# A change to a kernel

A Trainium2 kernel in raw Bass. Each change is traced through the code before it is run; then its result is given, and at the end why.

## The inputs

From the reference program:

~~~python
kernel_name = 'mk_xattn_ffn_d1_seqx_r4_1ac5d1'
~~~

The reference program's inputs, by name, type and shape:

~~~text
x: float32 [8, 256, 512]
ctx_2048: float32 [8, 256, 512]
_lenS2: int32 [8]
L0_xattn_w_q: float32 [512, 512]
L0_xattn_b_q: float32 [512]
L0_xattn_w_k: float32 [512, 512]
L0_xattn_b_k: float32 [512]
L0_xattn_w_v: float32 [512, 512]
L0_xattn_b_v: float32 [512]
L0_xattn_w_k_img: float32 [512, 512]
L0_xattn_b_k_img: float32 [512]
L0_xattn_w_v_img: float32 [512, 512]
L0_xattn_b_v_img: float32 [512]
L0_xattn_w_o: float32 [512, 512]
L0_xattn_b_o: float32 [512]
L0_xattn_g_q: float32 [512]
L0_xattn_g_k: float32 [512]
L0_xattn_g_k_img: float32 [512]
L0_ffn_router_weight: float32 [8, 512]
L0_ffn_router_bias: float32 [8]
L0_ffn_gate_up_proj: float32 [8, 512, 1024]
L0_ffn_gate_up_proj_bias: float32 [8, 1024]
L0_ffn_down_proj: float32 [8, 512, 512]
L0_ffn_down_proj_bias: float32 [8, 512]
~~~

## The kernel

This version passes the check below. Parts that the changes do not touch are left out, as marked.

~~~python
from collections import defaultdict
from contextlib import ExitStack
import numpy as np
import concourse.bass as bass
from concourse import mybir
F32 = mybir.dt.float32
F32R = mybir.dt.float32r
BF16 = mybir.dt.bfloat16
U32 = mybir.dt.uint32
I32 = mybir.dt.int32
ALU = mybir.AluOpType
ACT = mybir.ActivationFunctionType
AX = mybir.AxisListType.X
B = 8
S = 256
D = 512
NH = 16
HD = 32
C = 4
# ... lines 20 to 23 left out
SCALE = 1.0 / float(np.sqrt(np.float32(HD)))
ALPHA = 1.702
LIMIT = 7.0
NT = 24
BIG = 15
# ... lines 29 to 39 left out
BI = before({"B": 1, "S": 0})
SI = before({"B": 0, "S": 1})
RI = before({"B": 2, "S": 1})
UI = before({"B": 4, "S": 2})
def rows(i):
# ... lines 45 to 50 left out
EX = {
# ... lines 52 to 64 left out
    "C": {
# ... lines 66 to 70 left out
        "G.add": 116,
# ... lines 72 to 84 left out
TURNS = [use for *_, use in sorted([(step(i, "turn"), 0, r, ("x", i, r)) for i in range(NT) for r in rows(i)]
                                   + [(step(i, "act"), 1, 0, ("s", i, 0)) for i in range(NT) if KIND[i] == "S"])]
PERIOD = 100
AT = {
# ... lines 89 to 95 stand in the diff
    "V.place": 168, "V.weigh": 161, "V.base0": 188, "V.base1": 202, "A.ctx": -42, "A.xh0": -31, "A.xh1": -10,
    "A.sq_k0": -4, "A.sq_q0": 2, "A.sq_k1": 17, "A.sq_q1": 24, "A.nk0": -3, "A.nk1": 20, "A.hk0": 16, "A.hq0": 32,
    "A.hk1": 33, "A.hq1": 36, "A.v0": 37, "A.v1": 55, "A.m0": 55, "A.m1": 68, "A.m2": 93, "A.m3": 109, "A.exp0": 66,
    "A.exp1": 73, "A.exp2": 93, "A.exp3": 110, "A.oh0": 86, "A.oh1": 108, "A.oh2": 118, "A.oh3": 118, "A.r0": 138,
    "A.r1": 152, "A.gap": 166, "A.scores": 182, "G.ctx": -14, "G.xroot": -37, "G.root_k0": -13, "G.root_q0": -11,
    "G.root_k1": 5, "G.root_q1": 35, "G.ol0": 84, "G.ol1": 106, "G.ol2": 107, "G.ol3": 133, "G.root2_0": 148,
# ... lines 102 to 108 stand in the diff
FIRST = min(list(AT.values()) + list(ONCE.values()))
LAST = max(AT.values()) + PERIOD * (B - 1) + 1
# ... lines 111 to 117 stand in the diff
USES = {k: sorted((AT[n] + PERIOD * b, i, n, b) for i, n in enumerate(BANK) if BANK[n] == k and n != "fold" for b in range(B)) for k in (4, 5, 6, 7)}
USES[7] = sorted(USES[7] + [(ONCE["fold"], list(BANK).index("fold"), "fold", 0)])
LOGITS = [(n, b) for _, _, n, b in sorted((AT[n] + PERIOD * b, n[4], n, b) for n in AT if n[:4] in ("peak", "prob") for b in range(B))]
PLACE = {(n, b): i for k in USES for i, (_, _, n, b) in enumerate(USES[k])}
def count(k, engine, n):
    return sum((name in BY_ACT) == (engine == "act") for _, _, name, _ in USES[k][:n])
# ... lines 124 to 127 left out
    def wait_ge(self, semaphore, n):
        if n > self.past.get(id(semaphore), 0):
            self.engine.wait_ge(semaphore, n)
            self.past[id(semaphore)] = n
class Own:
# ... lines 133 to 136 left out
    def done(self, instruction):
        instruction.then_inc(self.semaphore, 1)
        self.n += 1
    def wait(self):
        self.program.wait_ge(self.semaphore, self.n)
def program(nc, x, ctxT, wqkvo, bias, bvT, bd3, rwT, wga, wgb, wd, cst, sel4, cm, gb2, out):
    hs = nc.dram_tensor("hs", (DUMP + 1, RW), F32, kind="Internal").ap()
    with ExitStack() as top:
        named = {}
        def S_(name):
            if name not in named:
                named[name] = top.enter_context(nc.semaphore(name))
            return named[name]
        def sb(ctx, name, shape, dt=F32, side=None):
            return ctx.enter_context(nc.sbuf_tensor(name, shape, dt, side=side))
        quad = top.enter_context(nc.psum_tensor("quad", [128, 4, 512], F32))
        bank = [quad[:, j, :] for j in range(4)] + [top.enter_context(nc.psum_tensor(f"bank{i}", [128, 512], F32))[:] for i in range(4, 8)]
        def emptied(name, b):
            k, i = BANK[name], PLACE[name, b]
            engine = "act" if name in BY_ACT else "dve"
            return S_(f"bank{k}_{engine}"), count(k, engine, i + 1)
        def bank_free(P, name, b):
            i = PLACE[name, b]
            if i:
                P.wait_ge(*emptied(*USES[BANK[name]][i - 1][2:]))
        def quad_free(P, name, b):
            i = LOGITS.index((name, b))
            if i:
                last, b0 = LOGITS[i - 1]
                P.wait_ge(S_("peak_out") if last[:4] == "peak" else S_("prob"), 4 * b0 + int(last[4]) + 1)
# ... lines 167 to 172 left out
        onef = sb(top, "onef", [128, 32])
# ... lines 174 to 181 left out
        NL = cmt[0:24, 57:58]
        NL2 = cmt[0:2, 58:59]
# ... lines 184 to 206 left out
        gr = sb(top, "gr", [128, NT, 2])
# ... lines 208 to 214 stand in the diff
        ctx = ExitStack()
        WH = [sb(ctx, f"wh{i}", [128, C * D], F32R) for i in range(3)]
# ... lines 217 to 223 left out
        hn = sb(ctx, "hn", [128, D])
# ... lines 225 to 231 stand in the diff
        st6 = sb(ctx, "st6", [128, 2, 6])
# ... lines 233 to 235 left out
        pf = [sb(ctx, f"pf{i}", [128, D]) for i in range(3)]
        sqj = [sb(ctx, f"sqj{i}", [128, D], BF16) for i in range(2)]
        ss = [sb(ctx, f"ss{i}", [128, 1]) for i in range(4)]
# ... lines 239 to 245 stand in the diff
        rec = sb(ctx, "rec", [128, S])
        of = [sb(ctx, f"of{i}", [128, S]) for i in range(2)]
        oh_ = sb(ctx, "oh", [128, C, S], F32R)
        ol_ = sb(ctx, "ol", [128, C, S], F32R)
        ms = [sb(ctx, f"ms{i}", [128, 1]) for i in range(4)]
# ... lines 251 to 257 stand in the diff
        rsB = [sb(ctx, f"rsb{i}", [128, 1]) for i in range(2)]
# ... lines 259 to 275 left out
        s3t = sb(ctx, "s3t", [24, 256], F32R)
        ctx.close()
        wraw = [pt[i][:].rearrange("p j n -> p (j n)") for i in range(2)]
        gkr = xb[1][:, 0, :]
        bvr = xb[1][:, 1, :]
# ... lines 281 to 294 stand in the diff
        raw = [sb(top, f"raw{i}", [128, DW]) for i in range(3)]
# ... lines 296 to 315 left out
        def xs_loads(i):
            return 16 * sum(len(rows(j)) for j in range(i % 2, i + 1, 2))
        def over_weights(P):
            P.wait_ge(S_("proj"), 6 * B)
            P.wait_ge(S_("ln_out"), 2 * B)
            P.wait_ge(S_("d_blank"), 32 * B)
        def over_attention(P):
            over_weights(P)
            P.wait_ge(S_("o_proj"), 2 * B)
        def over(P):
# ... lines 326 to 329 left out
            for t in range(2):
                P.wait_ge(S_(f"d_ob{t}"), 32 * B // 2)
# ... lines 332 to 343 stand in the diff
                    done = e.transpose(o[:, k * 128:(k + 1) * 128], src[:, k * 128:(k + 1) * 128], ident[:])
# ... lines 345 to 350 left out
            def project(b, i):
                name = UNITS[i]
                t = int(name[1])
                if name[0] == "q":
                    lh = [hth[:, c, t * 128:(t + 1) * 128] for c in range(C)]
                    ll = [htl[:, c, t * 128:(t + 1) * 128] for c in range(C)]
                    P.wait_ge(*emptied("x1", b))
                else:
                    lh = [cth[:, c * S + t * 128:c * S + (t + 1) * 128] for c in range(C)]
                    ll = [ctl[:, c * S + t * 128:c * S + (t + 1) * 128] for c in range(C)]
# ... lines 361 to 363 left out
                o = bank[BANK[name]]
                for c in range(C):
                    P.wait_ge(S_("w_lo"), C * w + c + 1)
# ... lines 367 to 380 stand in the diff
                kh, qh = (kqh[i][b % 2] for i in range(2))
                kl, ql = (kql[i][b % 2] for i in range(2))
                P.wait_ge(*emptied("hq1", b))
# ... lines 384 to 395 left out
            def probs(b, g):
                kh, qh = (kqh[i][b % 2] for i in range(2))
                kl, ql = (kql[i][b % 2] for i in range(2))
                P.wait_ge(*emptied(f"m{g}", b))
                P.wait_ge(S_("sel_set"), 1)
                quad_free(P, f"prob{g}", b)
# ... lines 402 to 411 left out
            def values(b, g):
                v = 4 * b + g
                P.wait_ge(S_("prob"), v + 1)
                P.wait_ge(*emptied("v0", b))
# ... lines 416 to 428 stand in the diff
                P.wait_ge(S_("d_bv"), 16)
                bank_free(P, "fold", 0)
# ... lines 431 to 433 left out
            def out_project(b, t):
                lh = [oh_[:, c, t * 128:(t + 1) * 128] for c in range(C)]
                ll = [ol_[:, c, t * 128:(t + 1) * 128] for c in range(C)]
                rh = [WH[3][:, c * D:(c + 1) * D] for c in range(C)]
# ... lines 438 to 448 stand in the diff
                turn(bank[6], hr[t], 4).then_inc(S_("r_turned"), 1)
            def router(b):
                for t in range(2):
                    P.wait_ge(*emptied(f"r{t}", b))
                P.wait_ge(S_("d_rw"), 16)
                bank_free(P, "router", b)
                for t in range(2):
                    for c in range(C):
                        done = e.matmul(bank[BANK["router"]][:, t * 8:t * 8 + 8], h2t[t][:, c * 128:(c + 1) * 128],
                                        rw[:, c * NE:(c + 1) * NE], start=c == 0, stop=c == C - 1)
                done.then_inc(S_("logits"), 1)
            def rank(b):
                r = bank[BANK["rank"]]
# ... lines 462 to 464 left out
                bank_free(P, "rank", b)
# ... lines 466 to 470 left out
            def turn_scores(b):
                P.wait_ge(S_("score3"), b + 1)
                bank_free(P, "scores", b)
                for t in range(2):
                    done = e.transpose(bank[BANK["scores"]][0:24, t * 128:(t + 1) * 128], sc3[:, t, :, :].rearrange("p a e -> p (a e)"), ident[:])
                done.then_inc(S_("sc_turned"), 1)
            def add_bias(b, t):
# ... lines 478 to 484 stand in the diff
                        turn_norm(b, t)
                for i in range(6):
                    for b in at(s, UNITS[i]):
                        project(b, i)
                for i in range(4):
                    for b in at(s, "h" + UNITS[i]):
                        turn_head(b, i)
                for g in range(4):
# ... lines 493 to 496 left out
                    for b in at(s, f"prob{g}"):
# ... lines 498 to 500 left out
                if s == ONCE["fold"]:
# ... lines 502 to 529 left out
            def bank_of_tile(i, u):
# ... lines 531 to 534 left out
                P.wait_ge(S_("prob"), 4 * B)
# ... lines 536 to 540 left out
            def gate_up(i, m):
                p = i % 2
                k = bank_of_tile(i, m)
                for h in range(2):
                    o = k[:, h * 256:(h + 1) * 256]
                    for c in range(C):
                        off = (c % 2) * 1024 + h * 512 + m * 128
                        lh = wh[p][:, c // 2, off:off + 128]
                        ll = wl[p][:, c // 2, off:off + 128]
# ... lines 550 to 553 left out
            def gates_or_ups(i, h):
                p = i % 2
                o = bank_of_tile(i, h)
                for c in range(C):
                    off = (c % 2) * 1024 + h * 512
                    rh = wh[p][:, c // 2, off:off + 512]
                    rl = wl[p][:, c // 2, off:off + 512]
# ... lines 561 to 564 left out
                P.wait_ge(S_("gbt"), 1)
                e.matmul(o, oh16[SI[i] % 2][32:48, :], gbt[:, h * 512:(h + 1) * 512], start=False, stop=True).then_inc(S_("gate_up"), 1)
# ... lines 567 to 569 left out
            def down(i, r):
                p = i % 2
                n = RI[i] + r
                lh = [ah[p][:, c, r * 128:(r + 1) * 128] for c in range(C)]
                ll = [al[p][:, c, r * 128:(r + 1) * 128] for c in range(C)]
                rh = [wh[p][:, 2, c * D:(c + 1) * D] for c in range(C)]
                rl = [wl[p][:, 2, c * D:(c + 1) * D] for c in range(C)]
# ... lines 577 to 583 left out
                three(bank[6 + n % 2], lh, ll, rh, rl).then_inc(S_("down"), 1)
# ... lines 585 to 598 left out
        def vector(e):
# ... lines 600 to 602 left out
            e.memset(onef[:], 1.0).then_inc(S_("onef_set"), 1)
            e.memset(half[:], -0.5).then_inc(S_("half_set"), 1)
            own.done(e.memset(mx[:], 0.0))
            def norm_stats(b):
# ... lines 607 to 610 left out
                own.wait()
                own.done(e.bn_aggr(mv[:, 0, :], st6[:, 0, :]))
                e.bn_aggr(mv[:, 1, :], st6[:, 1, :]).then_inc(S_("ln_var"), 1)
            def norm(b, t):
                P.wait_ge(S_("ln_root"), b + 1)
                P.wait_ge(S_("n_turned"), 2 * b + t)
                own.wait()
                e.tensor_scalar(hn[:], xt[:, t, :], mv[:, t, 0:1], rs[:, t:t + 1], ALU.subtract, ALU.mult).then_inc(S_("ln_out"), 1)
            def norm_low(b, t):
                P.wait_ge(S_("n_hi"), 2 * b + t + 1)
                e.tensor_tensor(htl[:, :, t * 128:(t + 1) * 128], bank[6].rearrange("p (c n) -> p c n", c=4),
                                hth[:, :, t * 128:(t + 1) * 128].bitcast(F32), ALU.subtract).then_inc(emptied(f"x{t}", b)[0], 1)
            def weight_low(w):
                for c in range(C):
# ... lines 625 to 640 stand in the diff
                P.wait_ge(S_("d_tri"), 16)
                e.tensor_copy(tri[:], trir).then_inc(S_("tri_set"), 1)
                P.wait_ge(S_("d_gg"), 16)
                P.wait_ge(S_("d_gk"), 16)
                e.tensor_tensor(gg[:], gg[:], gkr, ALU.mult).then_inc(S_("gg_set"), 1)
            def more_constants():
                own.done(e.tensor_copy(run[:], EBASE))
                for k, v in ((0, 128.0), (9, 0.0)):
                    own.done(e.memset(vb[:, k:k + 1], v))
# ... lines 650 to 669 stand in the diff
                    own.done(e.tensor_copy(gbt[:, h * D:(h + 1) * D], gbr[h]))
                own.wait()
                for h in range(2):
                    i = e.scalar_tensor_tensor(out=gbt[:, h * D:(h + 1) * D], in0=gbt[:, h * D:(h + 1) * D].bitcast(F32), scalar=NLG, in1=gbr[h],
                                               op0=ALU.mult, op1=ALU.add)
                    if h == 0:
                        own.done(i)
                i.then_inc(S_("gbt"), 1)
            def normalise(b, i):
                u = 4 * b + i
# ... lines 680 to 688 stand in the diff
                P.wait_ge(S_("logit"), 4 * (b - 1))
                e.tensor_tensor(kql[i % 2][b % 2][:, :, t * 128:(t + 1) * 128], bank[6].rearrange("p (c n) -> p c n", c=4),
                                kqh[i % 2][b % 2][:, :, t * 128:(t + 1) * 128].bitcast(F32), ALU.subtract
                                ).then_inc(emptied("h" + UNITS[i], b)[0], 1)
            def reduce_peak(b, g):
                n = 4 * b + g
                P.wait_ge(S_("peak"), n + 1)
                P.wait_ge(S_("m_turned"), n)
# ... lines 697 to 702 stand in the diff
                own.done(e.transpose(den[:], bank[7][:, 256:512]))
                own.wait()
                own.done(e.reciprocal(r8[:], den[:].rearrange("p (k n) -> p k n", n=32)[:, :, 0]))
                own.wait()
                own.done(e.tensor_copy(den[:].rearrange("p (k n) -> p k n", n=32), r8[:].unsqueeze(2).to_broadcast([128, 8, 32])))
                own.wait()
                own.done(e.transpose(rec[:], den[:]))
                own.wait()
                P.wait_ge(S_("o_lo"), v - 1)
                e.tensor_tensor(of[v % 2][:], bank[7][:, 0:256], rec[:], ALU.mult).then_inc(emptied(f"val{g}", b)[0], 1)
# ... lines 713 to 719 stand in the diff
                own.wait()
                P.wait_ge(S_("hr"), n - 1)
                e.bn_aggr(mvB[t][:], st6B[:]).then_inc(S_("var2"), 1)
            def norm_rows(b, t):
                n = 2 * b + t
# ... lines 725 to 731 stand in the diff
                e.tensor_scalar(hr[t][:, 0:512], xb[b % 2][:, t, :], mvB[t][:, 0:1], rsB[t][:, 0:1], ALU.subtract, ALU.mult).then_inc(S_("hr"), 1)
            def choose(b):
                P.wait_ge(S_("logits"), b + 1)
                P.wait_ge(S_("d_cm"), 16)
                e.tensor_tensor(lg[:].rearrange("p t e -> p (t e)"), bank[BANK["router"]][:, 0:16], RB, ALU.add).then_inc(emptied("router", b)[0], 1)
                P.wait_ge(*emptied("router", b))
                for t in range(2):
                    own.done(e.max(m8[:, t, :], lg[:, t, :]))
                own.wait()
# ... lines 741 to 744 left out
                own.wait()
                own.done(e.tensor_copy(ixf[:], ix[:]))
                own.wait()
                own.done(e.tensor_tensor(oht[:], IOTA, ixf[:, :, 0:2].unsqueeze(3).to_broadcast([128, 2, 2, NE]), ALU.is_equal))
                own.wait()
                P.wait_ge(S_("ranked"), b)
                e.tensor_tensor(M[:], oht[:, :, 0, :], oht[:, :, 1, :], ALU.add).then_inc(S_("picked"), 1)
            def weigh(b):
                P.wait_ge(S_("gap_exp"), b + 1)
                own.done(e.tensor_scalar(se[:], ee[:], 1.0, None, ALU.add))
                own.wait()
                own.done(e.reciprocal(wa[:], se[:]))
                own.wait()
# ... lines 758 to 760 left out
                own.wait()
                for t in range(2):
                    P.wait_ge(S_(f"d_sc{t}"), 32 * b)
                    own.done(e.tensor_copy(hr[t][:, 520:521], TOK[:, 2 * b + t:2 * b + t + 1]))
                    own.wait()
                    e.scalar_tensor_tensor(out=hr[t][:, 512:520], in0=oht[:, t, 1, :], scalar=wb[:, t:t + 1],
                                           in1=tmp8[:, t, :], op0=ALU.mult, op1=ALU.add).then_inc(S_("weighed"), 1)
# ... lines 768 to 771 left out
                own.wait()
# ... lines 773 to 778 left out
            def place(b):
                P.wait_ge(S_("ranked"), b + 1)
                own.done(e.tensor_tensor(pos[:], bank[BANK["rank"]][:, 0:16].rearrange("p (t e) -> p t e", t=2),
                                         run[:].unsqueeze(1).to_broadcast([128, 2, NE]), ALU.add))
                own.wait()
                e.tensor_tensor(run[:], bank[BANK["rank"]][:, 16:24], run[:], ALU.add).then_inc(emptied("rank", b)[0], 1)
                own.done(e.tensor_tensor(pr[:], oht[:], pos[:].unsqueeze(2).to_broadcast([128, 2, 2, NE]), ALU.mult))
                own.wait()
                own.done(e.tensor_reduce(sl[:], pr[:].rearrange("p t j e -> p (t j) e"), AX, ALU.add))
                own.wait()
# ... lines 789 to 791 left out
                P.wait_ge(*emptied("rank", b))
            def add_base(b, t):
                P.wait_ge(S_("biased"), 2 * b + t + 1)
                e.tensor_tensor(xb[b % 2][:, t, :], bank[BANK[f"bias{t}"]], xb[b % 2][:, t, :], ALU.add).then_inc(emptied(f"bias{t}", b)[0], 1)
            def chain(instruction):
                own.done(instruction)
                own.wait()
            def tiles():
                P.wait_ge(*emptied("rank", B - 1))
# ... lines 801 to 806 left out
                own.wait()
# ... lines 808 to 857 left out
            for s in range(FIRST, LAST):
# ... lines 859 to 866 stand in the diff
                    bias_table()
                if s == ONCE["V.more"]:
                    more_constants()
                for b in at(s, "V.stats"):
                    norm_stats(b)
                for t in range(2):
                    for b in at(s, f"V.hn{t}"):
# ... lines 874 to 879 stand in the diff
                for i in range(4):
                    for b in at(s, "V.l" + UNITS[i]):
                        head_low(b, i)
# ... lines 883 to 888 stand in the diff
                    for b in at(s, f"V.res{t}"):
# ... lines 890 to 900 left out
                for part in range(3):
                    if s == ONCE[f"V.e{part}"]:
# ... lines 903 to 906 left out
            def x_low(i):
# ... lines 908 to 916 left out
                e.tensor_tensor(pw[:, 0:n, :], xs[p][:, 0:n, 512:520], ohE[:, i, :].unsqueeze(1).to_broadcast([128, n, NE]),
                                ALU.mult).then_inc(S_("pw"), 1)
# ... lines 919 to 926 left out
                e.tensor_reduce(ww[i % 3][:, 0:n], pw[:, 0:n, :], AX, ALU.add).then_inc(S_("ww"), 1)
                P.wait_ge(S_("ww"), i + 1)
            def gate(i, m):
# ... lines 930 to 935 left out
                e.tensor_scalar(ga[q][:], bank[u % 4][:, 0:256], gb[i % 2][:, m:m + 1], LIMIT, ALU.add, ALU.min).then_inc(S_("gate_in"), 1)
            def activate(n):
# ... lines 938 to 944 left out
                e.tensor_tensor(sg[q][:], up[q][:], sg[q][:], ALU.mult).then_inc(S_("glu"), 1)
# ... lines 946 to 955 left out
            def ups(i):
# ... lines 957 to 962 left out
                e.tensor_tensor(sgs[:], gus[:, 1, :], sgs[:], ALU.mult).then_inc(S_("s_act"), 1)
# ... lines 964 to 990 left out
        def scalar(e):
            P = Program(e)
            def norm_high(b, t):
                P.wait_ge(S_("n_turned"), 2 * b + t + 1)
                P.wait_ge(S_("proj"), 6 * (b - 1) + 4)
                e.activation(hth[:, :, t * 128:(t + 1) * 128], bank[6].rearrange("p (c n) -> p c n", c=4), ACT.Copy).then_inc(S_("n_hi"), 1)
            def weight_high(w):
                for c in range(C):
                    P.wait_ge(S_(f"d_w{w}" if w else f"d_w0{c}"), 16)
                    p = slice(c * D, (c + 1) * D)
                    e.activation(WH[w][:, p], wraw[w % 2][:, p], ACT.Copy).then_inc(S_("w_hi"), 1)
            def context_high(b):
                P.wait_ge(S_("d_c"), 16 * (b + 1))
# ... lines 1004 to 1019 stand in the diff
                P.wait_ge(S_("logit"), 4 * (b - 1))
                e.activation(kqh[i % 2][b % 2][:, :, t * 128:(t + 1) * 128], bank[6].rearrange("p (c n) -> p c n", c=4),
# ... lines 1022 to 1029 stand in the diff
                e.activation(nm[g % 2][:], bank[6][:, 0:256], ACT.Copy).then_inc(emptied(f"m{g}", b)[0], 1)
            def probs(b, g):
                v = 4 * b + g
                P.wait_ge(S_("logit"), v + 1)
                P.wait_ge(S_("value"), v - 1)
                P.wait_ge(S_("w_lo"), 16)
                P.wait_ge(S_("bv_wo"), 1)
                e.activation(pt[v % 2][:].rearrange("p j n -> p (j n)"), quad[:].rearrange("p j n -> p (j n)"), ACT.Exp,
                             scale=SCALE).then_inc(S_("prob"), 1)
            def out_high(b, g):
# ... lines 1040 to 1046 stand in the diff
                P.wait_ge(S_("logits"), b)
                e.activation(h2t[t][:], bank[6], ACT.Copy).then_inc(emptied(f"r{t}", b)[0], 1)
            def split_high(i, part):
                p = i % 2
                P.wait_ge(S_(f"d_raw{part}") if i else S_(f"d_first{part}"), 16 * max(i, 1))
                P.wait_ge(*((S_("gate_up"), UI[max(i - 1, 0)]) if part < 2 else (S_("down"), RI[max(i - 1, 0)])))
# ... lines 1053 to 1056 left out
                e.activation(wh[p][:, part, :], raw[part][:, 0:GW], ACT.Copy).then_inc(S_(f"e_hi{part}"), 1)
            for s in range(FIRST, LAST):
                for w in range(4):
                    if s == ONCE[f"A.w{w}"]:
                        weight_high(w)
                for b in at(s, "A.ctx"):
                    context_high(b)
                for t in range(2):
                    for b in at(s, f"A.xh{t}"):
                        norm_high(b, t)
                for i in range(4):
                    for b in at(s, "A.sq_" + UNITS[i]):
# ... lines 1069 to 1094 left out
                for b in at(s, "A.scores"):
                    P.wait_ge(S_("sc_turned"), b + 1)
                    P.wait_ge(S_("biased"), 2 * b)
                    e.activation(s3t[:], bank[BANK["scores"]][0:24, 0:256], ACT.Copy).then_inc(emptied("scores", b)[0], 1)
            def x_high(i):
                p = i % 2
                for r in rows(i):
# ... lines 1102 to 1104 left out
                    e.activation(xh[p][:, :, r * 128:(r + 1) * 128], bank[k].rearrange("p (c n) -> p c n", c=4),
                                 ACT.Copy).then_inc(S_("x_hi"), 1)
            def up_and_sigmoid(i, m):
# ... lines 1108 to 1112 left out
                e.activation(up[q][:], bank[u % 4][:, 256:512], ACT.Identity, bias=gb[i % 2][:, 4 + m:5 + m]).then_inc(S_("up_in"), 1)
                P.wait_ge(S_("act_lo"), n - 2)
                e.activation(sg[q][:], ga[q][:], ACT.Sigmoid, scale=ALPHA).then_inc(S_("sigm"), 1)
            def act_high(n):
# ... lines 1117 to 1120 left out
                e.activation(ah[i % 2][:, m, :], sg[n % 3][:], ACT.Copy).then_inc(S_("act_hi"), 1)
            def sigmoid(i):
                P.wait_ge(S_("gate_in"), UI[i] + 1)
                P.wait_ge(S_("s_turned"), SI[i])
                e.activation(sgs[:], gus[:, 0, :], ACT.Sigmoid, scale=ALPHA).then_inc(S_("s_sigm"), 1)
            def turned_high(i):
# ... lines 1127 to 1130 left out
                e.activation(ah[p][:, :, 0:128], bank[k].rearrange("p (c n) -> p c n", c=4), ACT.Copy).then_inc(S_("s_hi"), 1)
            def scale_rows(i, r):
# ... lines 1133 to 1136 left out
                e.activation(ys[n % 2][:], bank[6 + n % 2], ACT.Copy, scale=ww[i % 3][:, r:r + 1]).then_inc(S_("scaled"), 1)
# ... lines 1138 to 1156 left out
        def gpsimd(e):
# ... lines 1158 to 1160 left out
            own.wait()
            e.memset(dump[:, 520:521], float(SKIP)).then_inc(S_("dump_set"), 1)
            P.wait_ge(S_("half_set"), 1)
            def root(dst, var, tmp, eps, exponent, sem):
                own.done(e.tensor_scalar(tmp, var, eps, None, ALU.add))
                own.wait()
                e.tensor_tensor(dst, tmp, exponent, ALU.pow).then_inc(sem, 1)
            def context_low(b):
                P.wait_ge(S_("ctx_hi"), b + 1)
                P.wait_ge(S_("proj"), 6 * b)
                e.tensor_tensor(ctl[:], cr[:], cth[:].bitcast(F32), ALU.subtract).then_inc(S_("ctx_lo"), 1)
            for s in range(FIRST, LAST):
# ... lines 1173 to 1177 left out
                    root(rs[:], mv[:, :, 1], ve[:], LN_EPS, half[:], S_("ln_root"))
                for i in range(4):
# ... lines 1180 to 1186 stand in the diff
                        v = 4 * b + g
                        P.wait_ge(S_("o_hi"), v + 1)
                        P.wait_ge(S_("o_proj"), 2 * b)
                        e.tensor_tensor(ol_[:, g, :], of[v % 2][:], oh_[:, g, :].bitcast(F32), ALU.subtract).then_inc(S_("o_lo"), 1)
# ... lines 1191 to 1194 left out
                for b in at(s, "G.slots"):
# ... lines 1196 to 1198 left out
                    for t in range(2):
                        P.wait_ge(S_("hr"), 2 * b + t + 1)
                        for j in range(2):
                            n = 2 * t + j
                            e.indirect_dma_start(
                                hs, bass.IndirectOffsetOnAxis(ap=si[b % 2][:, n:n + 1], axis=0), hr[t][:], None).then_inc(S_(f"d_sc{t}"), 16)
# ... lines 1205 to 1222 left out
            def add_rows(i):
# ... lines 1224 to 1228 left out
                for r in rows(i):
                    n = RI[i] + r
                    P.wait_ge(S_("scaled"), n + 1)
                    e.indirect_dma_start(
                        out, bass.IndirectOffsetOnAxis(ap=ti[:, 2 * i + r:2 * i + r + 1], axis=0), ys[n % 2][:], None,
                        bounds_check=T - 1, oob_is_err=False, compute_op=ALU.add).then_inc(S_(f"d_add{n % 2}"), 16)
            for s in range(EFIRST, ELAST):
# ... lines 1236 to 1241 left out
                for i in tile_at(s, "G.add"):
                    add_rows(i)
        def sync(e):
# ... lines 1245 to 1255 left out
            def load_residual(b):
                P.wait_ge(S_(f"d_ob{b % 2}"), 32 * (b // 2))
# ... lines 1258 to 1264 stand in the diff
            for c in range(C):
# ... lines 1266 to 1278 stand in the diff
            load_x(1)
            load_weight(3)
            e.dma_start(bvr, bvT).then_inc(S_("d_bv"), 16)
            e.dma_start(bdr, bd3).then_inc(S_("d_bd"), 16)
# ... lines 1283 to 1287 left out
            for s in range(FIRST, LAST):
# ... lines 1289 to 1292 left out
                for b in at(s, "S.blank"):
                    P.wait_ge(S_("w_hi"), 4)
                    for t in range(2):
                        r0 = b * S + t * 128
                        e.dma_start(hs[0:DUMP, :].rearrange("(e n) w -> e n w", e=NE)[:, r0:r0 + 128, :].rearrange("e p w -> p e w"),
                                    WH[0][:, 0:RW].bitcast(F32).unsqueeze(1).to_broadcast([128, NE, RW])).then_inc(S_("d_blank"), 16)
# ... lines 1299 to 1305 left out
                for t in range(2):
                    for b in at(s, f"S.out{t}"):
                        P.wait_ge(*emptied(f"bias{t}", b))
                        e.dma_start(out[b * S + t * 128:b * S + (t + 1) * 128, :], xb[b % 2][:, t, :]).then_inc(S_(f"d_ob{b % 2}"), 16)
# ... lines 1310 to 1319 left out
def constants():
# ... lines 1321 to 1332 left out
    first = np.where(big, 2 * np.array(BI[:NT]), 2 * BIG + np.array(SI[:NT]) - 1)
    first[0] = -1
# ... lines 1335 to 1383 left out
~~~

## The check

Each version is built for the chip and then run in the instruction-level simulator with its race detector on. The run must end, and the outputs must be finite and agree with the reference within bounds. A version can fail by a data race, a semaphore race, a deadlock, NaN or inf, wrong values, a read of memory that it has not written, or a refusal by the build. The simulator fills memory that was never written with NaN and refuses most reads of bytes that still belong to an earlier tile.

## Change 1, to the kernel above

~~~diff
--- before.py
+++ after.py
@@ -89,7 +89,8 @@
     "x0": -25, "x1": -19, "k0": -14, "q0": -11, "k1": 4, "q1": 5, "v0": 30, "v1": 35, "hk0": -2, "hq0": 9, "hk1": 24,
     "hq1": 28, "peak0": 32, "peak1": 54, "peak2": 75, "peak3": 87, "m0": 37, "m1": 71, "m2": 82, "m3": 89, "prob0": 50,
     "prob1": 73, "prob2": 84, "prob3": 101, "val0": 55, "val1": 82, "val2": 89, "val3": 104, "o0": 122, "o1": 124,
-    "r0": 130, "r1": 134, "router": 144, "rank": 153, "scores": 175, "bias0": 183, "bias1": 189, "V.stats": -44,
+    "r0": 130, "r1": 134, "router": 144, "rank": 153, "scores": 175, "bias0": 183, "bias1": 189, "V.bk0": -8, "V.bq0": -5, "V.bk1": 10, "V.bq1": 11, "V.xb": 60, "V.sum0": 68, "V.sum1": 76, "V.sum2": 93,
+    "V.sum3": 112, "V.stats": -44,
     "V.hn0": -42, "V.hn1": -33, "V.xl0": -22, "V.xl1": -19, "V.nq0": 8, "V.nq1": 18, "V.lk0": 16, "V.lq0": 21,
     "V.lk1": 27, "V.lq1": 38, "V.max0": 51, "V.max1": 59, "V.max2": 80, "V.max3": 91, "V.div0": 72, "V.div1": 86,
     "V.div2": 94, "V.div3": 117, "V.res0": 121, "V.res1": 128, "V.row0": 143, "V.row1": 145, "V.choose": 156,
@@ -102,7 +103,7 @@
     "G.root2_1": 160, "G.slots": 166, "S.load": -67, "S.resid": 37, "S.out0": 178, "S.out1": 214, "S.blank": 64,
 }
 ONCE = {
-    "A.w0": -74, "A.w1": -6, "A.w2": 4, "A.w3": 27, "V.w0": -41, "V.rows": -3, "V.first": 2, "V.w1": -1, "V.w2": 18,
+    "A.w0": -74, "A.w1": -6, "A.w2": 4, "A.w3": 27, "V.w0": -41, "V.first": 2, "V.w1": -1, "V.w2": 18,
     "V.gates": 102, "V.more": 58, "V.w3": 48, "fold": 13, "A.e0": 796, "V.e0": 795, "A.e1": 806, "V.e1": 810,
     "A.e2": 813, "V.e2": 825, "S.e": 766,
 }
@@ -111,7 +112,7 @@
 BANK = {"x0": 6, "x1": 6, "k0": 4, "q0": 5, "k1": 4, "q1": 5, "v0": 4, "v1": 5, "hk0": 6, "hq0": 6, "hk1": 6, "hq1": 6,
         "m0": 6, "val0": 7, "m1": 6, "val1": 7, "m2": 6, "val2": 7, "m3": 6, "val3": 7, "fold": 7,
         "o0": 4, "r0": 6, "o1": 5, "r1": 6, "router": 4, "rank": 5, "scores": 4, "bias0": 5, "bias1": 4}
-BY_ACT = {"k0", "k1", "v0", "v1", "scores", "m0", "m1", "m2", "m3", "r0", "r1"}
+BY_ACT = {"v0", "v1", "scores", "m0", "m1", "m2", "m3", "r0", "r1"}
 def at(s, name):
     b, rest = divmod(s - AT[name], PERIOD)
     return (b,) if rest == 0 and 0 <= b < B else ()
@@ -208,7 +209,7 @@
         gf = sb(top, "gf", [128, NT, 2])
         Ei = sb(top, "Ei", [128, NT])
         ohE = sb(top, "ohE", [128, NT, NE])
-        br = sb(top, "br", [128, 3 * D], F32R)
+        tab = sb(top, "tab", [128, 2 * D], F32R)
         gx = sb(top, "gx", [128, 2 * NT], U32)
         wx = sb(top, "wx", [128, NT], U32)
         ba = sb(top, "ba", [128, NT])
@@ -225,7 +226,8 @@
         WH.append(sb(ctx, "wh3", [128, C * D], F32R))
         WL.append(sb(ctx, "wl3", [128, C * D], F32R))
         gg = sb(ctx, "gg", [128, D])
-        one2 = sb(ctx, "one2", [2, 128], F32R)
+        bkq = [sb(ctx, f"b{n}", [128, D]) for n in "kq"]
+        bob = sb(ctx, "bob", [128, D])
         den = sb(ctx, "den", [128, S])
         r8 = sb(ctx, "r8", [128, 8])
         sel = sb(ctx, "sel", [128, C, 128], F32R)
@@ -239,7 +241,8 @@
         sr = [sb(ctx, f"sr{i}", [128, 1]) for i in range(4)]
         kqh = [[sb(ctx, f"{n}h{i}", [128, C, S], F32R) for i in range(2)] for n in "kq"]
         kql = [[sb(ctx, f"{n}l{i}", [128, C, S], F32R) for i in range(2)] for n in "kq"]
-        vt = [sb(ctx, f"vt{i}", [128, 2 * D]) for i in range(2)]
+        vt = sb(ctx, "vt", [128, 2 * D])
+        ps = sb(ctx, "ps", [128, 4, 256])
         pt = [sb(ctx, f"pt{i}", [128, 4, 512]) for i in range(2)]
         mx = sb(ctx, "mx", [128, 2, 128])
         nm = [sb(ctx, f"nm{i}", [128, S], F32R) for i in range(2)]
@@ -251,7 +254,6 @@
         xb = [sb(ctx, f"xb{i}", [128, 2, D]) for i in range(2)]
         hr = [sb(ctx, f"hr{i}", [128, RW]) for i in range(2)]
         h2t = [sb(ctx, f"h2t{i}", [128, 512]) for i in range(2)]
-        bds = sb(ctx, "bds", [24, D], F32R)
         st6B = sb(ctx, "st6b", [128, 6])
         mvB = [sb(ctx, f"mvb{i}", [128, 2]) for i in range(2)]
         veB = [sb(ctx, f"veb{i}", [128, 1]) for i in range(2)]
@@ -281,14 +283,12 @@
         bdr = xb[0][0:24, 0, :]
         gbr = [hr[i][32:48, 0:512] for i in range(2)]
         bdh = oh_[0:24, 0:2, :].rearrange("p c n -> p (c n)")
-        brr = hr[0][0:2, 0:512]
-        brk = [pf[i][0:2, :] for i in range(2)]
-        brh = oh_[0:2, 0:4, :].rearrange("p c n -> p (c n)")
         selr = pf[2][:]
         trir = xb[0][:, 1, 0:128]
         dump = hr[1][0:1, :]
         UNITS = ("k0", "q0", "k1", "q1", "v0", "v1")
-        gbt = br[32:48, 0:2 * D]
+        gbt = tab[32:48, :]
+        bds = tab[0:24, 0:D]
         W = {"k": 0, "q": 1, "v": 2, "o": 3}
         wh = [sb(top, "eh0", [128, 3, GW], F32R)]
         wl = [sb(top, "el0", [128, 3, GW], F32R)]
@@ -332,12 +332,12 @@
                 P.wait_ge(S_(f"d_sc{t}"), 32 * B)
         def tensor(e):
             P = Program(e)
-            def three(o, lh, ll, rh, rl, more=False):
+            def three(o, lh, ll, rh, rl):
                 n = len(lh)
                 for c in range(n):
                     e.matmul(o, lh[c], rh[c], start=c == 0, stop=False)
                     e.matmul(o, lh[c], rl[c], start=False, stop=False)
-                    done = e.matmul(o, ll[c], rh[c], start=False, stop=c == n - 1 and not more)
+                    done = e.matmul(o, ll[c], rh[c], start=False, stop=c == n - 1)
                 return done
             def turn(o, src, n):
                 for k in range(n):
@@ -367,14 +367,11 @@
                     rh = WH[w][:, c * D:(c + 1) * D]
                     e.matmul(o, lh[c], rh, start=c == 0, stop=False)
                     e.matmul(o, lh[c], WL[w][:, c * D:(c + 1) * D], start=False, stop=False)
-                    done = e.matmul(o, ll[c], rh, start=False, stop=c == C - 1 and w == 2)
-                if w < 2:
-                    P.wait_ge(S_("br"), 2)
-                    done = e.matmul(o, one2[:], br[0:2, w * D:(w + 1) * D], start=False, stop=True)
+                    done = e.matmul(o, ll[c], rh, start=False, stop=c == C - 1)
                 done.then_inc(S_("proj"), 1)
             def turn_head(b, i):
                 u = 4 * b + i
-                P.wait_ge(*emptied(UNITS[i], b))
+                P.wait_ge(S_("scaled_k" if i % 2 == 0 else "scaled_q"), 2 * b + i // 2 + 1)
                 bank_free(P, "h" + UNITS[i], b)
                 turn(bank[6], pf[u % 3], 4).then_inc(S_("h_turned"), 1)
             def peak(b, g):
@@ -416,13 +413,14 @@
                 P.wait_ge(*emptied("v1", b))
                 P.wait_ge(S_("onef_set"), 1)
                 bank_free(P, f"val{g}", b)
-                for half_ in range(2):
-                    for t in range(2):
-                        for j in range(4):
-                            c0 = t * D + g * 128 + 32 * j
-                            lhs = onef[:] if half_ else vt[b % 2][:, c0:c0 + 32]
-                            done = e.matmul(bank[7][32 * j:32 * j + 32, half_ * 256:half_ * 256 + 256], lhs,
-                                            pt[v % 2][:, j, t * 256:(t + 1) * 256], start=t == 0, stop=t == 1)
+                for t in range(2):
+                    for j in range(4):
+                        c0 = t * D + g * 128 + 32 * j
+                        e.matmul(bank[7][32 * j:32 * j + 32, 0:256], vt[:, c0:c0 + 32], pt[v % 2][:, j, t * 256:(t + 1) * 256],
+                                 start=t == 0, stop=t == 1)
+                P.wait_ge(S_("added"), v + 1)
+                for j in range(4):
+                    done = e.matmul(bank[7][32 * j:32 * j + 32, 256:512], onef[:], ps[:, j, :], start=True, stop=True)
                 done.then_inc(S_("value"), 1)
             def fold_bias():
                 P.wait_ge(S_("d_w3"), 16)
@@ -438,11 +436,8 @@
                 rl = [WL[3][:, c * D:(c + 1) * D] for c in range(C)]
                 P.wait_ge(S_("o_lo"), 4 * b + 4)
                 P.wait_ge(S_("w_lo"), 16)
-                P.wait_ge(S_("bo_set"), 1)
                 bank_free(P, f"o{t}", b)
-                o = bank[BANK[f"o{t}"]]
-                three(o, lh, ll, rh, rl, more=True)
-                e.matmul(o, one2[:], br[0:2, 2 * D:3 * D], start=False, stop=True).then_inc(S_("o_proj"), 1)
+                three(bank[BANK[f"o{t}"]], lh, ll, rh, rl).then_inc(S_("o_proj"), 1)
             def turn_rows(b, t):
                 P.wait_ge(S_("hr"), 2 * b + t + 1)
                 bank_free(P, f"r{t}", b)
@@ -478,7 +473,7 @@
                 P.wait_ge(*emptied("scores", b))
                 P.wait_ge(S_("bds"), 1)
                 bank_free(P, f"bias{t}", b)
-                e.matmul(bank[BANK[f"bias{t}"]], s3t[:, t * 128:(t + 1) * 128], bds[:], start=True, stop=True).then_inc(S_("biased"), 1)
+                e.matmul(bank[BANK[f"bias{t}"]], s3t[:, t * 128:(t + 1) * 128], bds, start=True, stop=True).then_inc(S_("biased"), 1)
             for s in range(FIRST, LAST):
                 for t in range(2):
                     for b in at(s, f"x{t}"):
@@ -625,16 +620,13 @@
                     P.wait_ge(S_("w_hi"), C * w + c + 1)
                     p = slice(c * D, (c + 1) * D)
                     e.tensor_tensor(WL[w][:, p], wraw[w % 2][:, p], WH[w][:, p].bitcast(F32), ALU.subtract).then_inc(S_("w_lo"), 1)
-            def bias_rows():
-                P.wait_ge(S_("d_br"), 32)
-                P.wait_ge(S_("d_cm"), 16)
-                own.done(e.memset(one2[:].bitcast(F32), 1.0))
-                for n in range(2):
-                    own.done(e.tensor_copy(brh[:, n * D:(n + 1) * D], brk[n]))
-                own.wait()
-                for n in range(2):
-                    e.scalar_tensor_tensor(out=br[0:2, n * D:(n + 1) * D], in0=brh[:, n * D:(n + 1) * D].bitcast(F32), scalar=NL2, in1=brk[n],
-                                           op0=ALU.mult, op1=ALU.add).then_inc(S_("br"), 1)
+            def add_bias(b, i):
+                u = 4 * b + i
+                P.wait_ge(S_("proj"), 6 * b + i + 1)
+                P.wait_ge(S_(f"d_b{i % 2}"), 16)
+                P.wait_ge(S_("sel_set"), 1)
+                P.wait_ge(S_("h_turned"), u - 2)
+                e.tensor_tensor(pf[u % 3][:], bank[BANK[UNITS[i]]], bkq[i % 2][:], ALU.add).then_inc(emptied(UNITS[i], b)[0], 1)
             def first_constants():
                 P.wait_ge(S_("d_sel"), 16)
                 e.tensor_copy(sel[:].rearrange("p c n -> p (c n)"), selr).then_inc(S_("sel_set"), 1)
@@ -650,20 +642,18 @@
                 own.done(e.memset(vend[:, 9:10], 0.0))
                 own.done(e.memset(ends[:, 0:1], 0.0))
                 P.wait_ge(S_("d_bd"), 16)
-                P.wait_ge(S_("br"), 2)
                 own.done(e.tensor_copy(bdh, bdr))
                 own.wait()
-                e.scalar_tensor_tensor(out=bds[:], in0=bdh.bitcast(F32), scalar=NL, in1=bdr,
+                e.scalar_tensor_tensor(out=bds, in0=bdh.bitcast(F32), scalar=NL, in1=bdr,
                                        op0=ALU.mult, op1=ALU.add).then_inc(S_("bds"), 1)
                 P.wait_ge(S_("bv_wo"), 1)
                 P.wait_ge(S_("d_bo"), 16)
-                e.tensor_tensor(brr, bank[7][0:2, :], brr, ALU.add).then_inc(emptied("fold", 0)[0], 1)
+                e.tensor_tensor(bob[:], bank[7], bob[:], ALU.add).then_inc(emptied("fold", 0)[0], 1)
+                P.wait_ge(S_("bds"), 1)
+            def add_out_bias(b):
                 P.wait_ge(*emptied("fold", 0))
-                P.wait_ge(S_("bds"), 1)
-                own.done(e.tensor_copy(brh[:, 0:D], brr))
-                own.wait()
-                e.scalar_tensor_tensor(out=br[0:2, 2 * D:3 * D], in0=brh[:, 0:D].bitcast(F32), scalar=NL2, in1=brr,
-                                       op0=ALU.mult, op1=ALU.add).then_inc(S_("bo_set"), 1)
+                P.wait_ge(S_(f"d_xb{b % 2}"), 16 * (b // 2 + 1))
+                e.tensor_tensor(xb[b % 2][:], xb[b % 2][:], bob[:].unsqueeze(1).to_broadcast([128, 2, D]), ALU.add).then_inc(S_("xb_bias"), 1)
             def bias_table():
                 P.wait_ge(S_("d_gb"), 32)
                 for h in range(2):
@@ -680,9 +670,8 @@
                 P.wait_ge(S_("root"), u + 1)
                 P.wait_ge(S_("gg_set"), 1)
                 P.wait_ge(S_("sel_set"), 1)
-                P.wait_ge(S_("h_turned"), u - 2)
-                e.scalar_tensor_tensor(out=pf[u % 3][:], in0=bank[BANK[UNITS[i]]], scalar=sr[i][:, 0:1], in1=gg[:],
-                                       op0=ALU.mult, op1=ALU.mult).then_inc(emptied(UNITS[i], b)[0], 1)
+                e.scalar_tensor_tensor(out=pf[u % 3][:], in0=pf[u % 3][:], scalar=sr[i][:, 0:1], in1=gg[:],
+                                       op0=ALU.mult, op1=ALU.mult).then_inc(S_("scaled_q"), 1)
             def head_low(b, i):
                 t = i // 2
                 P.wait_ge(S_("h_hi"), 4 * b + i + 1)
@@ -697,6 +686,11 @@
                 P.wait_ge(S_("dve_own"), 1)
                 e.tensor_reduce(mx[:].rearrange("p t (j k) -> p j t k", k=32)[:, :, :, g], quad[:].rearrange("p j (t n) -> p j t n", t=2),
                                 AX, ALU.max, negate=True).then_inc(S_("peak_out"), 1)
+            def add_keys(b, g):
+                v = 4 * b + g
+                P.wait_ge(S_("prob"), v + 1)
+                P.wait_ge(S_("value"), v)
+                e.tensor_tensor(ps[:], pt[v % 2][:, :, 0:256], pt[v % 2][:, :, 256:512], ALU.add).then_inc(S_("added"), 1)
             def divide(b, g):
                 v = 4 * b + g
                 P.wait_ge(S_("value"), v + 1)
@@ -713,7 +707,7 @@
             def residual(b, t):
                 n = 2 * b + t
                 P.wait_ge(S_("o_proj"), n + 1)
-                P.wait_ge(S_(f"d_xb{b % 2}"), 16 * (b // 2 + 1))
+                P.wait_ge(S_("xb_bias"), b + 1)
                 e.tensor_tensor(xb[b % 2][:, t, :], bank[BANK[f"o{t}"]], xb[b % 2][:, t, :], ALU.add).then_inc(emptied(f"o{t}", b)[0], 1)
                 P.wait_ge(*emptied(f"o{t}", b))
                 own.done(e.bn_stats(st6B[:], xb[b % 2][:, t, :]))
@@ -725,7 +719,6 @@
                 P.wait_ge(S_("root2"), n + 1)
                 P.wait_ge(S_("var2"), n + 1)
                 P.wait_ge(S_(f"d_sc{t}"), 32 * b)
-                P.wait_ge(S_("bo_set"), 1)
                 own.wait()
                 P.wait_ge(S_("gbt"), 1)
                 P.wait_ge(S_("d_dump"), 16)
@@ -859,8 +852,6 @@
                 for w in range(4):
                     if s == ONCE[f"V.w{w}"]:
                         weight_low(w)
-                if s == ONCE["V.rows"]:
-                    bias_rows()
                 if s == ONCE["V.first"]:
                     first_constants()
                 if s == ONCE["V.gates"]:
@@ -874,6 +865,11 @@
                         norm(b, t)
                     for b in at(s, f"V.xl{t}"):
                         norm_low(b, t)
+                for b in at(s, "V.xb"):
+                    add_out_bias(b)
+                for i in range(4):
+                    for b in at(s, "V.b" + UNITS[i]):
+                        add_bias(b, i)
                 for i in (1, 3):
                     for b in at(s, "V.n" + UNITS[i]):
                         normalise(b, i)
@@ -883,6 +879,8 @@
                 for g in range(4):
                     for b in at(s, f"V.max{g}"):
                         reduce_peak(b, g)
+                    for b in at(s, f"V.sum{g}"):
+                        add_keys(b, g)
                     for b in at(s, f"V.div{g}"):
                         divide(b, g)
                 for t in range(2):
@@ -1004,16 +1002,14 @@
                 P.wait_ge(S_("proj"), 6 * b)
                 e.activation(cth[:], cr[:], ACT.Copy).then_inc(S_("ctx_hi"), 1)
             def square(b, i):
-                P.wait_ge(S_("proj"), 6 * b + i + 1)
+                P.wait_ge(*emptied(UNITS[i], b))
                 P.wait_ge(S_("root"), 4 * (b - 1) + i + 1)
                 P.wait_ge(S_("squared"), 4 * b + i - 1)
-                e.activation(sqj[i % 2][:], bank[BANK[UNITS[i]]], ACT.Square, scale=float(1.0 / np.sqrt(D)), accum_out=ss[i][:]).then_inc(S_("squared"), 1)
+                e.activation(sqj[i % 2][:], pf[(4 * b + i) % 3][:], ACT.Square, scale=float(1.0 / np.sqrt(D)), accum_out=ss[i][:]).then_inc(S_("squared"), 1)
             def normalise(b, i):
                 u = 4 * b + i
                 P.wait_ge(S_("root"), u + 1)
-                P.wait_ge(S_("sel_set"), 1)
-                P.wait_ge(S_("h_turned"), u - 2)
-                e.activation(pf[u % 3][:], bank[BANK[UNITS[i]]], ACT.Copy, scale=sr[i][:, 0:1]).then_inc(emptied(UNITS[i], b)[0], 1)
+                e.activation(pf[u % 3][:], pf[u % 3][:], ACT.Copy, scale=sr[i][:, 0:1]).then_inc(S_("scaled_k"), 1)
             def head_high(b, i):
                 t = i // 2
                 P.wait_ge(S_("h_turned"), 4 * b + i + 1)
@@ -1022,8 +1018,8 @@
                              ACT.Copy).then_inc(S_("h_hi"), 1)
             def value_copy(b, t):
                 P.wait_ge(S_("proj"), 6 * b + 5 + t)
-                P.wait_ge(S_("value"), 4 * (b - 1))
-                e.activation(vt[b % 2][:, t * D:(t + 1) * D], bank[BANK[f"v{t}"]], ACT.Copy).then_inc(emptied(f"v{t}", b)[0], 1)
+                P.wait_ge(S_("value"), 4 * b)
+                e.activation(vt[:, t * D:(t + 1) * D], bank[BANK[f"v{t}"]], ACT.Copy).then_inc(emptied(f"v{t}", b)[0], 1)
             def max_copy(b, g):
                 P.wait_ge(S_("m_turned"), 4 * b + g + 1)
                 P.wait_ge(S_("logit"), 4 * b + g - 1)
@@ -1040,7 +1036,7 @@
                 v = 4 * b + g
                 P.wait_ge(*emptied(f"val{g}", b))
                 P.wait_ge(S_("o_proj"), 2 * b)
-                P.wait_ge(S_("bo_set"), 1)
+                P.wait_ge(S_("bds"), 1)
                 e.activation(oh_[:, g, :], of[v % 2][:], ACT.Copy).then_inc(S_("o_hi"), 1)
             def row_copy(b, t):
                 P.wait_ge(S_("r_turned"), 2 * b + t + 1)
@@ -1180,7 +1176,7 @@
                     for b in at(s, "G.root_" + UNITS[i]):
                         u = 4 * b + i
                         P.wait_ge(S_("squared"), u + 1)
-                        P.wait_ge(*emptied(UNITS[i], b - 1) if b else (S_("squared"), 0))
+                        P.wait_ge(S_("scaled_k" if i % 2 == 0 else "scaled_q"), 2 * (b - 1) + i // 2 + 1)
                         root(sr[i][:], ss[i][:], ms[i][:], RMS_EPS, half[:, 0:1], S_("root"))
                 for g in range(4):
                     for b in at(s, f"G.ol{g}"):
@@ -1258,7 +1254,7 @@
                 P.wait_ge(S_("bds"), 1)
                 P.wait_ge(S_("tri_set"), 1)
                 P.wait_ge(S_("gg_set"), 1)
-                P.wait_ge(S_("bo_set"), 1)
+                P.wait_ge(*emptied("fold", 0))
                 e.dma_start(xb[b % 2][:], x[b * S:(b + 1) * S, :].rearrange("(t p) d -> p t d", p=128)).then_inc(S_(f"d_xb{b % 2}"), 16)
             load_x(0)
             load_context(0)
@@ -1266,13 +1262,13 @@
                 e.dma_start(wraw[0][:, c * D:(c + 1) * D], wqkvo[0, :, c * D:(c + 1) * D]).then_inc(S_(f"d_w0{c}"), 16)
             e.dma_start(ident[:], cst[0]).then_inc(S_("d_ident"), 16)
             e.dma_start(cmt[:], cm).then_inc(S_("d_cm"), 16)
-            for n in range(2):
-                e.dma_start(brk[n], bias[1 - n, 0:2, :]).then_inc(S_("d_br"), 16)
+            e.dma_start(bkq[0][:], bias[1]).then_inc(S_("d_b0"), 16)
             load_weight(1)
+            e.dma_start(bkq[1][:], bias[0]).then_inc(S_("d_b1"), 16)
             e.dma_start(selr, sel4).then_inc(S_("d_sel"), 16)
             e.dma_start(gg[:], bias[2]).then_inc(S_("d_gg"), 16)
             e.dma_start(gkr, bias[3]).then_inc(S_("d_gk"), 16)
-            e.dma_start(brr, bias[4, 0:2, :]).then_inc(S_("d_bo"), 16)
+            e.dma_start(bob[:], bias[4]).then_inc(S_("d_bo"), 16)
             e.dma_start(trir, cst[1]).then_inc(S_("d_tri"), 16)
             load_weight(2)
             load_context(1)
~~~

### Trace

**Step 1. The hunks in order.**
- AT: adds V.bk0/bq0/bk1/bq1 = -8/-5/10/11, V.xb = 60 and V.sum0..3 = 68/76/93/112.
- ONCE: drops V.rows.
- BY_ACT: drops k0 and k1, so those uses of bank 4 count on `bank4_dve`.
- SBUF: `br` becomes `tab`; `one2`, `bds` and the second `vt` go; `bkq`, `bob` and `ps` come; `bds` and `gbt` become views of `tab`.
- Tensor engine: `three` loses `more`; the bias matmuls of q, k and o go; `turn_head` waits on `scaled_k`/`scaled_q`; the denominator matmuls use `ps` after a wait on `added`; `bias{t}` reads the view `bds`.
- Vector engine: `bias_rows` goes; `add_bias`, `add_out_bias` and `add_keys` come; `normalise` works in place on `pf`; the residual waits on `xb_bias`; `norm_rows` drops `bo_set`.
- Scalar engine: `square` reads `pf`; `normalise` is in place; `value_copy` uses the single `vt`; `out_high` waits on `bds`.
- Pool: `root` waits on `scaled_*`.
- Sync: the loads of `bkq` and `bob` replace the `brk` and `brr` loads; `load_residual` waits for the fold to be emptied.

**Step 2. Space.** `tab` saves 2048 bytes per partition. In the closed context, `one2` (512), `bds` (2048) and one `vt` (4096) go, while `bkq` (4096), `bob` (2048) and `ps` (4096) come. The net is +1536 bytes. The full total cannot be formed, because many allocations are left out.

**Step 3. Do the bank counters still match the order of the increments?** For bank 4, in the frame of batch 0, the uses run k0(1) 86, bias1(-1) 89, k1(1) 104, o0 122, v0(1) 130, router 144, scores 175. The vector engine releases at bk0 92, base1 102, bk1 110, res0 121, choose 156, which is the same order. Bank 5 runs bias0 83, q0 89, q1 105, o1 124, v1 135, rank 153; its vector releases run 88, 95, 111, 128, 168. The counts agree.

**Step 4. `pf` slots.** `add_bias` waits `h_turned >= u - 2`, so unit u-3, the former tenant of slot u%3, has been transposed. Slot 2 also holds `selr`; `P.wait_ge(S_("sel_set"), 1)` covers it. `square` waits `emptied(UNITS[i], b)`, which `add_bias` increments. The in-place scale waits on `root`, and root waits on `squared`, so the square's read precedes the overwrite.

**Step 5. `root` for b = 0.** The target is `2 * (b - 1) + i // 2 + 1`, which gives -1 or 0, and `if n > self.past.get(id(semaphore), 0)` skips it. For b = 1, i = 0 it is 1, the first k scale of batch 0. That matches `sr[0]`.

**Step 6. Views of `tab`.** `bds` is partitions 0 to 23 and `gbt` is partitions 32 to 47, so they are disjoint. The bias matmul pairs `s3t` (24 partitions from 0) with `bds` (24 from 0), which agree. `out_high` overwrites `oh_`, the home of `bdh`; its wait on `bds` follows the last read of `bdh`.

**Step 7. `ps` and `vt`.** `add_keys` waits `value >= v`, so unit v-1's denominator matmuls have read `ps` before it is rewritten. `value_copy` waits `value >= 4 * b`, so the previous batch's values are finished with the single `vt`. Both reads are ordered.

**Step 8. The new two-way link between tensor and vector.** `values` now holds `P.wait_ge(S_("added"), v + 1)`, between two groups of matmuls. The vector engine alone increments `added`, in `add_keys`. Each engine issues its own program in ascending s, so everything the vector engine issues before a sum must not need anything the tensor engine issues after the matching val. This is run by hand for g = 0, b = 0.
- Tensor: `"val0": 55`. At step 55 it waits `added >= 1`.
- Vector: `"V.sum0": 68`. At step 68 it would make `added` 1.

What does the vector engine wait for up to step 68? V.max1 at 59 needs peak1, which the tensor engine issues at 54, before val0. V.xb at 60 needs the fold and the residual load. V.hn0 for b = 1 falls at -42 + 100 = 58 and waits `n_turned >= 2`, both of batch 0.

**Step 9. V.hn1 for b = 1.** It falls at -33 + 100 = 67, one step before sum0. `norm` has `P.wait_ge(S_("n_turned"), 2 * b + t)`, which is 3 here. The body of `turn_norm` is left out, but `norm_high` waits `2 * b + t + 1`, so `n_turned` counts one per tile. The third is x0 of batch 1, which the tensor engine issues at -25 + 100 = 75. That lies after val0 at 55 in its program.

The cycle is therefore closed: the tensor engine stands at step 55 for `added` 1; that increment is behind `norm(1, 1)` at vector step 67; that instruction waits for x0(1) at tensor step 75. Does another engine break it? Only `add_keys` increments `added`, and the turns are tensor work. For b = 0 the same pair is harmless, since hn1 at -33 and x0 at -25 both precede val0.

Before the change `values` waited on no vector sum, so the tensor engine passed step 55 and went on to 75. The call sites of `values` are left out; the step `val0` in AT and the bank tables place it there.

**Step 10. A second cycle.** V.bq1 for b = 1 falls at 111 and waits `proj >= 10`, that is q1(1) at tensor step 105. The tensor engine meets val3(0) at 104, waiting `added >= 4` from V.sum3 at 112. The vector engine stands one step short, at 111. This is an independent cycle of the same kind. For sum2 (93), bk0(1) at 92 needs k0(1) at 86, before val2 at 89, so that one is clear.

**Step 11. Other places.** `add_out_bias` waits for the fold and the residual load; `residual` waits `xb_bias`, so its read of `xb` follows the bias addition. Both operands of the sums are in SBUF, and `add_bias` takes only one input from PSUM, within the limit the Trainium skill states for VectorE.

**Step 12. Weighing.** No printed line gives a race or wrong values. The cycle of step 9 depends on program order and waits alone, so it holds on every schedule and is met in the first batch; that of step 10 would come later. The forecast is that tensor and vector engines wait on each other for ever at val0 of batch 0.

Verdict before the run: it deadlocks (chance of passing: 4 in 100).

### Result

The version deadlocked.

~~~text
DeadlockException: Deadlock detected!
simulate(): machine quiescent with 59 timeline(s) still parked — deadlock:
  core 0 I-10942: parked on SemWait { wait: SyncWait { sync_type: semaphore, id: 220, ant_name: Some("squared"), wait_mode: sem_ge_imm, wait_value: Some(1), wait_reg: None }, receive_overhead_ns: 35 }
[cut]
~~~

## Trying a fix

The printed part of the message, which is cut, names one wait: `squared` for 1, Pool's wait in `root` for unit 0. `square(0, 0)` needs `emptied("k0", 0)` from `add_bias`. That call runs at V.bk0 = -8 and waits `sel_set` 1, which the same engine increments in `first_constants` at V.first = 2. Only slot 2 holds `selr`, so units 0 and 1 need no such wait. Behind it, V.bq0 = -5 waits `proj` 2; q0 needs `w_lo` 8, likely as w is 1 for q, from V.w1 = -1. Steps 9 and 10 hold too. A repair must restrict the wait to units from 2, put V.w1 between -8 and -5, V.sum0 before 67 and V.sum3 before 111. Moving vector steps leaves the bank order untouched.

~~~diff
--- before.py
+++ after.py
@@ -90,6 +90,6 @@
     "hq1": 28, "peak0": 32, "peak1": 54, "peak2": 75, "peak3": 87, "m0": 37, "m1": 71, "m2": 82, "m3": 89, "prob0": 50,
     "prob1": 73, "prob2": 84, "prob3": 101, "val0": 55, "val1": 82, "val2": 89, "val3": 104, "o0": 122, "o1": 124,
-    "r0": 130, "r1": 134, "router": 144, "rank": 153, "scores": 175, "bias0": 183, "bias1": 189, "V.bk0": -8, "V.bq0": -5, "V.bk1": 10, "V.bq1": 11, "V.xb": 60, "V.sum0": 68, "V.sum1": 76, "V.sum2": 93,
-    "V.sum3": 112, "V.stats": -44,
+    "r0": 130, "r1": 134, "router": 144, "rank": 153, "scores": 175, "bias0": 183, "bias1": 189, "V.bk0": -8, "V.bq0": -5, "V.bk1": 10, "V.bq1": 11, "V.xb": 60, "V.sum0": 66, "V.sum1": 76, "V.sum2": 93,
+    "V.sum3": 109, "V.stats": -44,
     "V.hn0": -42, "V.hn1": -33, "V.xl0": -22, "V.xl1": -19, "V.nq0": 8, "V.nq1": 18, "V.lk0": 16, "V.lq0": 21,
     "V.lk1": 27, "V.lq1": 38, "V.max0": 51, "V.max1": 59, "V.max2": 80, "V.max3": 91, "V.div0": 72, "V.div1": 86,
@@ -104,5 +104,5 @@
 }
 ONCE = {
-    "A.w0": -74, "A.w1": -6, "A.w2": 4, "A.w3": 27, "V.w0": -41, "V.first": 2, "V.w1": -1, "V.w2": 18,
+    "A.w0": -74, "A.w1": -6, "A.w2": 4, "A.w3": 27, "V.w0": -41, "V.first": 2, "V.w1": -6, "V.w2": 18,
     "V.gates": 102, "V.more": 58, "V.w3": 48, "fold": 13, "A.e0": 796, "V.e0": 795, "A.e1": 806, "V.e1": 810,
     "A.e2": 813, "V.e2": 825, "S.e": 766,
@@ -625,5 +625,5 @@
                 P.wait_ge(S_("proj"), 6 * b + i + 1)
                 P.wait_ge(S_(f"d_b{i % 2}"), 16)
-                P.wait_ge(S_("sel_set"), 1)
+                P.wait_ge(S_("sel_set"), 1 if u > 1 else 0)
                 P.wait_ge(S_("h_turned"), u - 2)
                 e.tensor_tensor(pf[u % 3][:], bank[BANK[UNITS[i]]], bkq[i % 2][:], ALU.add).then_inc(emptied(UNITS[i], b)[0], 1)
~~~

Unit 0 no longer waits on its own engine's later step, and w1 is split before bq0. At 66 the first sum needs prob0 (50), before val0; at 109 the last needs prob3 (101), before val3. Earlier vector steps need no tensor work behind those waits. The bank order stays. The remaining risk is a hidden wait in left-out lines, or a race where later weights overlie `bkq`, `bob` or `ps` after the changed layout. Chance of passing: 66 in 100.

The patched version passed the check.

The patched version passed, so in the simulator it builds, it fits, and the races that the forecast feared do not occur; it was not run on a chip. It cures the fault and keeps every part of the change. The three moves and the one changed wait had one run, so none is proven alone. That w is 1 for q stands in the printed table `W`; only the line in `project` that sets `w` is left out. "A repair must" is too strong: moving `"V.first"` before -8 would be another way to meet the `sel_set` wait, though it was not tried, and V.w1 need not follow step -8.

## Why change 1 failed

Two rules decide the case. An engine runs its own program in order, which follows from the code's loops and from the strict FIFO that the Trainium skill states for VectorE, so a wait for a semaphore that only a later instruction of the same engine raises can never be met. The same holds when the path back to that instruction leads through another engine.

In the first kernel the vector `normalise` held the `sel_set` wait at `"V.nq0": 8`, after both V.first at 2 and V.w1 at -1. The scalar `normalise` held one at `"A.nk0": -3`, but there the vector engine was free to go on and meet it. `values` waited for no vector sum.

Restricting the wait opens no race: `pf[0]` and `pf[1]` hold nothing before units 0 and 1, while unit 2 at `"V.bk1": 10` still waits, after step 2. A chip would hang too, since the wait cannot be met.

The trace in hindsight. The verdict came true by a wrong first cause. The trace rested its verdict on step 9, which found a cycle at steps 55, 67 and 75, but the vector engine stops at step -8. So "the tensor engine stands at step 55" in step 9 and "is met in the first batch" in step 12 do not describe this run. Step 4, "`P.wait_ge(S_("sel_set"), 1)` covers it", is where the trace erred: it asked whether the wait orders the bytes and not whether it can be met. Step 8's list of what the vector engine waits for up to step 68 is incomplete: it leaves out `add_bias` at -8 and -5. Step 12, "wait on each other for ever at val0 of batch 0", is false: the tensor engine likely stands already at q0, step -11, for `w_lo` from V.w1. Steps 9 and 10 recount correctly from the printed lines, but they rest on the left-out `turn_norm` and call sites, and neither cycle was reached by a run. The patched version lacks both, with sum0 at 66 and sum3 at 109.

To carry over. When a change adds or moves an instruction that waits, check for each of its waits which engine raises that semaphore and at which step; a wait on the same engine's later increment, directly or through another engine, hangs at the first trip where only that increment can meet it.
